# A change to a kernel

A Trainium2 kernel in raw Bass. Each change is traced through the code before it is run; then its result is given, and at the end why.

## The inputs

From the reference program:

~~~python
kernel_name = 'mk_xattn_seq_d1_seqx_r2_3674f1'
~~~

The reference program's inputs, by name, type and shape:

~~~text
x: float32 [16, 256, 2048]
ctx_4096: float32 [16, 256, 2048]
mask_Bx1x4096_ff1: float32 [16, 1, 2048]
L0_xattn_W_in: float32 [768, 256]
L0_xattn_b_in: float32 [768]
L0_xattn_W_out: float32 [256, 256]
L0_xattn_b_out: float32 [256]
~~~

## The kernel

This version passes the check below.

~~~python
from contextlib import ExitStack
import concourse.bass as bass
from concourse import mybir
F32 = mybir.dt.float32
F32R = mybir.dt.float32r
F16 = mybir.dt.float16
BF16 = mybir.dt.bfloat16
ALU = mybir.AluOpType
ACT = mybir.ActivationFunctionType
AX = mybir.AxisListType
P = 128
N, C, T = 16, 256, 2048
HEADS, CHUNK = 8, 64
DH = C // HEADS
G = C // P
UNIT = 512
STEP = 128
UB = T // UNIT
SB = T // STEP
SU = UNIT // STEP
MASKS = 5
CU = UNIT // CHUNK
QUARTER = P // 4
VS = 4
UNITS, STEPS = N * UB, N * SB
HI, LO = 0, 1
EPS = 1e-5
NEG = -1e9
SCALE = 1.0 / DH ** 0.5
NEG_ROWS = ((32, -51968.0), (2, -8585216.0), (1, -989855744.0))
assert 30 * NEG_ROWS[0][1] + NEG_ROWS[1][1] + NEG_ROWS[2][1] == NEG
W_Q, W_K, W_V, W_OUT = range(4)
W_ORDER = (W_K, W_Q, W_V, W_OUT)
FIRST = -12
LOOP_AT = 27
LOOPS = N - 3
LAST = STEPS + 16
class At:
    def __init__(self, b, i):
        self.b, self.i = b, i
        self.fixed = isinstance(b, int)
    def item(self, lag, period, per_batch, total):
        i = self.i - lag
        if i % period:
            return None
        n = i // period
        if self.fixed:
            return n if 0 <= self.b * per_batch + n < total else None
        assert 0 <= n and (LOOPS - 1) * per_batch + n < total
        return n
    def count(self, per_batch, n):
        return self.b * per_batch + n
def wait(eng, at, sem, per_batch, n, times=1):
    value = at.b * (per_batch * times) + n * times
    if at.fixed and value <= 0:
        return
    assert at.fixed or n > 0
    eng.wait_ge(sem, value)
def wait_all(eng, at, waits, registers):
    values = [(sem, at.b * (per_batch * times) + n * times) for sem, per_batch, n, times in waits]
    if at.fixed:
        values = [(sem, value) for sem, value in values if value > 0]
    else:
        assert all(n > 0 for _, _, n, _ in waits)
        for (sem, value), register in zip(values, registers):
            eng.reg_mov(register, value)
        values = [(sem, register) for (sem, _), register in zip(values, registers)]
    for sem, value in values:
        eng.wait_ge(sem, value)
def all_steps(eng, step):
    for i in range(FIRST, LAST):
        step(At(0, i))
def build(nc, x, ctx_in, masks, w_in, b_in, w_out, b_out, out):
    es = ExitStack()
    with es:
        def sb(name, shape, dt):
            return es.enter_context(nc.sbuf_tensor(name, shape, dt))
        def sem(name):
            return es.enter_context(nc.semaphore(name))
        es.enter_context(nc.allow_non_contiguous_dma(reason="bias vectors, once"))
        w_rows = sb("w_rows", [P, 4 * G, C], F32)
        w_t = sb("w_t", [P, 4 * G * G, P], F32)
        w_hi = sb("w_hi", [P, 4 * G * G, P], F32R)
        w_lo = sb("w_lo", [P, 4 * G * G, P], F32R)
        b_in_col = sb("b_in_col", [P, 3 * G], F32)
        b_out_col = sb("b_out_col", [P, G], F32)
        q_bias = sb("q_bias", [P, G], F32)
        y_bias = sb("y_bias", [P, G], F32)
        ident = sb("ident", [P, P], F32)
        neg_w = sb("neg_w", [P, CHUNK], BF16)
        minus_half, minus_one, eps = (sb(name, [P, G], F32) for name in ("minus_half", "minus_one", "eps"))
        ctx_raw = [sb(f"ctx_raw{i}", [P, G, UNIT], F32) for i in range(2)]
        ctx_hi = [sb(f"ctx_hi{i}", [P, G, UNIT], F32R) for i in range(2)]
        ctx_lo = [sb(f"ctx_lo{i}", [P, G, UNIT], F32R) for i in range(2)]
        x_sb = [sb(f"x_sb{i}", [P, G, UNIT], F32) for i in range(2)]
        mask = [sb(f"mask{i}", [P, UNIT], F32) for i in range(MASKS)]
        masked = [sb(f"masked{i}", [P, UNIT], BF16) for i in range(2)]
        q_sb = [sb(f"q_sb{i}", [P, G, 2, UNIT], F16) for i in range(2)]
        k_whole = [sb(f"k_whole{g}", [P, UNIT], F32) for g in range(G)]
        k_sb = [sb(f"k_sb{i}", [P, G, 2, UNIT], F16) for i in range(2)]
        v_sb = [sb(f"v_sb{i}", [P, 2, 2, C], F16) for i in range(VS)]
        row_max = [sb(f"row_max{i}", [P, 8], F32) for i in range(2)]
        row_sum = [sb(f"row_sum{i}", [P, 8], F32) for i in range(2)]
        row_inv = [sb(f"row_inv{i}", [P, 8], F32) for i in range(4)]
        probs = [sb(f"probs{i}", [P, 4 * P], F32) for i in range(4)]
        pt_hi = [sb(f"pt_hi{i}", [P, 4 * P], F16) for i in range(2)]
        pt_lo = [sb(f"pt_lo{i}", [P, 4 * P], F16) for i in range(2)]
        o_hi = [sb(f"o_hi{i}", [P, G, UNIT], F32R) for i in range(2)]
        o_lo = [sb(f"o_lo{i}", [P, G, UNIT], F32R) for i in range(2)]
        o_whole = [sb(f"o_whole{i}", [P, G, UNIT // 2], F32) for i in range(2)]
        y_sb = sb("y_sb", [P, UNIT], F32)
        z_sb = sb("z_sb", [P, UB, G, UNIT], F32)
        stats = sb("stats", [P, G, UB, 6], F32)
        mean_var = sb("mean_var", [P, G, 2], F32)
        var_eps = sb("var_eps", [P, G], F32)
        rstd = sb("rstd", [P, G], F32)
        shift = sb("shift", [P, G], F32)
        out_tiles = [w_rows[:, 4 * i:4 * i + 4, :].rearrange("p (g a) c -> p g (a c)", g=G) for i in range(UB // 2)]
        out_tiles += [w_t[:, 8 * i:8 * i + 8, :].rearrange("p (g a) c -> p g (a c)", g=G) for i in range(UB // 2)]
        def bank(name, banks=1):
            return es.enter_context(nc.psum_tensor(name, [P, banks * UNIT], F32))
        qk_bank = bank("qk_bank")
        vy_bank = bank("vy_bank")
        s_bank = bank("s_bank", 2)
        t_bank = [bank(f"t_bank{i}") for i in range(2)]
        o_bank = bank("o_bank", 2)
        w_loaded = [sem(f"w_loaded{k}") for k in range(4)]
        b_loaded, consts_ready, w_turned, w_copied, w_split, w_hi_done = (
            sem("b_loaded"), sem("consts_ready"), sem("w_turned"), sem("w_copied"), sem("w_split"), sem("w_hi_done"))
        q_bias_ready, y_bias_psum, y_bias_ready = sem("q_bias_ready"), sem("y_bias_psum"), sem("y_bias_ready")
        ident_zeroed, neg_zeroed = sem("ident_zeroed"), sem("neg_zeroed")
        ctx_loaded = [sem(f"ctx_loaded{i}") for i in range(2)]
        x_loaded = [sem(f"x_loaded{i}") for i in range(2)]
        mask_loaded = [sem(f"mask_loaded{i}") for i in range(MASKS)]
        stored = [sem(f"stored{i}") for i in range(UB)]
        ctx_hi_done, ctx_lo_done, masked_done = sem("ctx_hi_done"), sem("ctx_lo_done"), sem("masked_done")
        qk_proj, qk_hi_done = sem("qk_proj"), sem("qk_hi_done")
        k_lo_done, q_lo_done = sem("k_lo_done"), sem("q_lo_done")
        v_proj, v_hi_done, v_lo_done = sem("v_proj"), sem("v_hi_done"), sem("v_lo_done")
        scored, max_done, shifted, exp_done = sem("scored"), sem("max_done"), sem("shifted"), sem("exp_done")
        sum_done, inv_done, normed = sem("sum_done"), sem("inv_done"), sem("normed")
        turned, pt_hi_done = sem("turned"), sem("pt_hi_done")
        pt_lo_done = sem("pt_lo_done")
        attended, o_hi_done, o_lo_done = sem("attended"), sem("o_hi_done"), sem("o_lo_done")
        y_proj, y_masked, z_done = sem("y_proj"), sem("y_masked"), sem("z_done")
        aggregated, rstd_chain, rstd_done = sem("aggregated"), sem("rstd_chain"), sem("rstd_done")
        out_done = sem("out_done")
        def w_block(matrix, co, ci):
            return (matrix * G + co) * G + ci
        def scores_of(at, lag=0):
            return at.item(lag, 1, SB, STEPS)
        def qk_of(at, lag=0):
            return at.item(-5 + lag, 1, SB, UNITS * 4)
        def half_of(banks, i):
            return banks[:, UNIT * i:UNIT * (i + 1)]
        def qk_bank_of(j):
            return half_of(o_bank, j - 1) if j in (1, 2) else qk_bank[:, :]
        def v_of(at, lag=0):
            return at.item(-3 + lag, 2, SB // 2, UNITS * 2)
        def o_of(at, lag=0):
            return at.item(5 + lag, 2, SB // 2, UNITS * 2)
        def y_of(at, lag=0):
            return at.item(10 + lag, 2, SB // 2, UNITS * G)
        def first_unit(at, v):
            return at.fixed and at.b == 0 and v == 0
        def ctx_load_of(at):
            return at.item(-12, 4, UB, UNITS)
        def ctx_split_of(at, lag=0):
            return at.item(-7 + lag, 4, UB, UNITS)
        def mask_load_of(at):
            return at.item(-4, 4, UB, UNITS)
        def masked_of(at):
            return at.item(-2, 4, UB, UNITS)
        def x_load_of(at):
            return at.item(7, 4, UB, UNITS)
        def rstd_of(at):
            return at.item(26, SB, 1, N)
        def out_of(at, lag=0):
            for v in range(UB):
                n = at.item(27 + lag + v, SB, 1, N)
                if n is not None:
                    return n, v
            return None
        def turn_bank(k):
            return half_of(s_bank, k) if k < 2 else t_bank[k - 2][:, :]
        def o_halves():
            return o_bank[:, :].rearrange("p (c x) -> p c x", c=2)[:, :, 0:UNIT // 2] \
                .rearrange("p c (g s t) -> p (g s) c t", g=G, s=2)
        def o_tile(c, g, s):
            return half_of(o_bank, c)[:, (g * 2 + s) * CHUNK:(g * 2 + s + 1) * CHUNK]
        def s_rows():
            return s_bank[:, :].rearrange("p (b x) -> p b x", b=2)[:, :, 0:UNIT // 2] \
                .rearrange("p b (a k) -> p b a k", k=CHUNK)
        def by_row(tile):
            return tile[:, :].rearrange("p (b a) -> p b a", b=2)
        def v_part(w, part):
            return v_sb[w % VS][:, :, part, :]
        def v_bank():
            return vy_bank[:, :].rearrange("p (a c) -> p a c", a=2)
        block = es.enter_context(nc.Block())
        @block.sync
        def _(sp):
            ctx_v = ctx_in.rearrange("n (g p) t -> n p g t", p=P)
            x_v = x.rearrange("n (g p) t -> n p g t", p=P)
            out_v = out.rearrange("n (g p) t -> n g p t", p=P)
            def tokens(v):
                t0 = v % UB * UNIT
                return slice(t0, t0 + UNIT)
            def load_context(at):
                v = ctx_load_of(at)
                sp.dma_start(ctx_raw[v % 2][:, :, :], ctx_v[at.b + v // UB, :, :, tokens(v)]) \
                  .then_inc(ctx_loaded[v % 2], 16)
            for k, m in enumerate(W_ORDER):
                if m == W_OUT:
                    src = w_out.rearrange("(t p) c -> p t c", p=P)
                else:
                    src = w_in.rearrange("(m t p) c -> m p t c", p=P, t=G)[m, :, :, :]
                sp.dma_start(w_rows[:, m * G:(m + 1) * G, :], src).then_inc(w_loaded[k], 16)
                if k == 0:
                    load_context(At(0, FIRST))
            sp.dma_start(b_in_col[:, :], b_in.rearrange("(t p) -> p t", p=P)).then_inc(b_loaded, 16)
            sp.dma_start(b_out_col[:, :], b_out.rearrange("(t p) -> p t", p=P)).then_inc(b_loaded, 16)
            registers = [sp.alloc_register(f"wait{k}") for k in range(5)]
            def step(at):
                waits = []
                v_ctx, v_mask, v_x = ctx_load_of(at), mask_load_of(at), x_load_of(at)
                if v_ctx is not None:
                    waits.append((ctx_lo_done, UB * G, (v_ctx - 1) * G, 1))
                if v_mask is not None:
                    waits.append((y_masked, UB * G, (v_mask - MASKS + 1) * G, 1))
                if v_x is not None:
                    waits.append((z_done, UB * G, (v_x - 1) * G, 1))
                wait_all(sp, at, waits, registers)
                if v_ctx is not None and not first_unit(at, v_ctx):
                    load_context(at)
                if v_mask is not None:
                    v = v_mask
                    row = masks[at.b + v // UB, :, tokens(v)]
                    sp.dma_start(mask[v % MASKS][:, :], row.to_broadcast([P, UNIT])) \
                      .then_inc(mask_loaded[v % MASKS], 16)
                if v_x is not None:
                    v = v_x
                    sp.dma_start(x_sb[v % 2][:, :, :], x_v[at.b + v // UB, :, :, tokens(v)]) \
                      .then_inc(x_loaded[v % 2], 16)
                bv = out_of(at, 1)
                if bv is not None:
                    n, v = bv
                    wait(sp, at, out_done, UB * G, n * UB * G + (v + 1) * G)
                    sp.dma_start(out_v[at.b + n, :, :, tokens(v)].rearrange("g p t -> p g t"), out_tiles[v]) \
                      .then_inc(stored[v], 16)
            all_steps(sp, step)
            for s in stored:
                sp.wait_ge(s, 16 * N + 16)
        @block.gpsimd
        def _(pool):
            pool.memset(ident[:, :], 0.0).then_inc(ident_zeroed, 1)
            for tile, value in ((minus_half, -0.5), (minus_one, -1.0), (eps, EPS)):
                pool.memset(tile[:, :], value).then_inc(consts_ready, 1)
            pool.wait_ge(ident_zeroed, 1)
            pool.affine_select(out=ident[:, :], in_=ident[:, :], compare_op=ALU.not_equal, fill=1.0, base=0,
                               pattern=[[-1, P]], channel_multiplier=1).then_inc(consts_ready, 1)
            def step(at):
                y = y_of(at, 1)
                if y is not None:
                    v, g = y // G, y % G
                    wait(pool, at, y_masked, UB * G, y + 1)
                    if g == 0:
                        wait(pool, at, x_loaded[v % 2], UB // 2, v // 2 + 1, 16)
                    wait(pool, at, out_done, UB * G, y - UB * G + 1)
                    pool.tensor_tensor(z_sb[:, v % UB, g, :], y_sb[:, :], x_sb[v % 2][:, g, :], ALU.add) \
                        .then_inc(z_done, 1)
                j = qk_of(at, 1)
                if j is not None and j % 4 < G:
                    v, g = j // 4, j % 4
                    wait(pool, at, qk_hi_done, SB, j + 1)
                    pool.tensor_tensor(k_sb[v % 2][:, g, LO, :], k_whole[g][:, :], k_sb[v % 2][:, g, HI, :], ALU.subtract) \
                        .then_inc(k_lo_done, 1)
                r = scores_of(at, 1)
                if r is not None:
                    wait(pool, at, inv_done, SB, r + 1)
                    p3 = probs[r % 4][:, :].rearrange("p (a k) -> p a k", k=CHUNK)
                    inv = row_inv[r % 4][:, :].unsqueeze(2).to_broadcast([P, 8, CHUNK])
                    pool.tensor_tensor(p3, p3, inv, ALU.mult).then_inc(normed, 1)
                n = rstd_of(at)
                if n is not None:
                    wait(pool, at, aggregated, 1, n + 1)
                    wait(pool, at, out_done, UB * G, n * UB * G)
                    pool.tensor_tensor(var_eps[:, :], mean_var[:, :, 1], eps[:, :], ALU.add).then_inc(rstd_chain, 1)
                    wait(pool, at, rstd_chain, 1, n + 1)
                    pool.tensor_tensor(rstd[:, :], var_eps[:, :], minus_half[:, :], ALU.pow).then_inc(rstd_done, 1)
                    wait(pool, at, rstd_done, 3, 3 * n + 1)
                    pool.tensor_tensor(shift[:, :], mean_var[:, :, 0], rstd[:, :], ALU.mult).then_inc(rstd_done, 1)
                    wait(pool, at, rstd_done, 3, 3 * n + 2)
                    pool.tensor_tensor(shift[:, :], shift[:, :], minus_one[:, :], ALU.mult).then_inc(rstd_done, 1)
                h = o_of(at, 1)
                if h is not None:
                    v, cols = h // 2, slice(256 * (h % 2), 256 * (h % 2) + 256)
                    wait(pool, at, o_hi_done, SB // 2, h + 1)
                    pool.tensor_tensor(o_lo[v % 2][:, :, cols], o_whole[h % 2][:, :, :],
                                       o_hi[v % 2][:, :, cols].bitcast(F32), ALU.subtract).then_inc(o_lo_done, 1)
                v = ctx_split_of(at)
                if v is not None:
                    wait(pool, at, ctx_hi_done, UB, v + 1)
                    for ci in range(G if v else 1):
                        wait(pool, at, ctx_hi_done, UB, v + 1)
                        pool.tensor_tensor(ctx_lo[v % 2][:, ci, :], ctx_raw[v % 2][:, ci, :],
                                           ctx_hi[v % 2][:, ci, :].bitcast(F32), ALU.subtract).then_inc(ctx_lo_done, 1)
            all_steps(pool, step)
        @block.scalar
        def _(act):
            for s in stored:
                act.sem_inc(s, 16)
            def split_context(at):
                v = ctx_split_of(at)
                wait(act, at, ctx_loaded[v % 2], UB // 2, v // 2 + 1, 16)
                wait(act, at, v_proj, SB // 2, 2 * (v - 1))
                nc.scalar.activation(ctx_hi[v % 2][:, :, :], ctx_raw[v % 2][:, :, :], ACT.Copy) \
                    .then_inc(ctx_hi_done, 1)
            def copy_weights(order):
                m = W_ORDER[order]
                act.wait_ge(w_turned, order + 1)
                src = turn_bank(order).rearrange("p (a c) -> p a c", c=P)
                scale = SCALE if m == W_Q else 1.0
                nc.scalar.activation(w_hi[:, 4 * m:4 * m + 4, :], src, ACT.Copy, scale=scale).then_inc(w_hi_done, 1)
                nc.scalar.activation(w_t[:, 4 * m:4 * m + 4, :], src, ACT.Copy, scale=scale).then_inc(w_copied, 1)
            copy_weights(0)
            split_context(At(0, -7))
            copy_weights(1)
            act.wait_ge(b_loaded, 32)
            nc.scalar.mul(q_bias[:, :], b_in_col[:, 0:G], SCALE).then_inc(q_bias_ready, 1)
            act.wait_ge(q_bias_ready, 1)
            def step(at):
                w = v_of(at, 1)
                if w is not None:
                    wait(act, at, v_proj, SB // 2, w + 1)
                    wait(act, at, attended, SB, 2 * (w - VS) + 2)
                    nc.scalar.activation(v_part(w, HI), v_bank(), ACT.Copy).then_inc(v_hi_done, 1)
                v = ctx_split_of(at)
                if v is not None and not first_unit(at, v):
                    split_context(at)
                bv = out_of(at)
                if bv is not None:
                    n, v = bv
                    wait(act, at, rstd_done, 3, 3 * n + 3)
                    wait(act, at, stored[v], 1, n + 1, 16)
                    for g in range(G):
                        nc.scalar.activation(out_tiles[v][:, g, :], z_sb[:, v, g, :], ACT.Identity,
                                             bias=shift[:, g:g + 1], scale=rstd[:, g:g + 1]).then_inc(out_done, 1)
                r = scores_of(at, 3)
                if r is not None:
                    wait(act, at, turned, SB, r + 1)
                    wait(act, at, attended, SB, r - 1)
                    nc.scalar.activation(pt_hi[r % 2][:, :], t_bank[r % 2][:, :], ACT.Copy).then_inc(pt_hi_done, 1)
                h = o_of(at)
                if h is not None:
                    v, half = h // 2, h % 2
                    wait(act, at, attended, SB, 2 * h + 2)
                    wait(act, at, y_proj, UB * G, (v - 1) * G)
                    wait(act, at, o_lo_done, SB // 2, h - 1)
                    whole = o_whole[h % 2][:, :, :].rearrange("p g (s c t) -> p (g s) c t", c=2, t=CHUNK)
                    nc.scalar.activation(whole, o_halves(), ACT.Copy)
                    nc.scalar.activation(
                        o_hi[v % 2][:, :, 256 * half:256 * half + 256].rearrange("p g (s c t) -> p g s c t", c=2, t=CHUNK),
                        o_halves(), ACT.Copy).then_inc(o_hi_done, 1)
                r = scores_of(at)
                if r is not None:
                    wait(act, at, shifted, SB, r + 1)
                    nc.scalar.activation(probs[r % 4][:, :], probs[r % 4][:, :], ACT.Exp).then_inc(exp_done, 1)
                j = qk_of(at)
                if j is not None:
                    v, g = j // 4, j % 2
                    wait(act, at, qk_proj, SB, j + 1)
                    wait(act, at, scored, SB, (v - 1) * SU)
                    if j % 4 < G:
                        bias = b_in_col[:, G + g:G + g + 1]
                        wait(act, at, k_lo_done, UB * G, (v - 1) * G + g + 1)
                        nc.scalar.activation(k_whole[g][:, :], qk_bank_of(j), ACT.Identity, bias=bias)
                        nc.scalar.activation(k_sb[v % 2][:, g, HI, :], qk_bank_of(j), ACT.Identity, bias=bias) \
                            .then_inc(qk_hi_done, 1)
                    else:
                        nc.scalar.activation(q_sb[v % 2][:, g, HI, :], qk_bank_of(j), ACT.Identity,
                                             bias=q_bias[:, g:g + 1]).then_inc(qk_hi_done, 1)
                if at.i in (-4, -3):
                    copy_weights(at.i + 6)
            all_steps(act, step)
        @block.vector
        def _(dve):
            for k, (rows, part) in enumerate(NEG_ROWS):
                if k:
                    dve.wait_ge(neg_zeroed, 4 * k)
                for quarter in range(4):
                    first = QUARTER * quarter
                    dve.memset(neg_w[first:first + rows, :], part).then_inc(neg_zeroed, 1)
            def split_weights(k):
                m = W_ORDER[k]
                dve.wait_ge(w_copied, k + 1)
                dve.tensor_tensor(w_lo[:, 4 * m:4 * m + 4, :], w_t[:, 4 * m:4 * m + 4, :],
                                  w_hi[:, 4 * m:4 * m + 4, :].bitcast(F32), ALU.subtract).then_inc(w_split, 1)
            split_weights(0)
            dve.wait_ge(ctx_hi_done, 1)
            dve.tensor_tensor(ctx_lo[0][:, 1, :], ctx_raw[0][:, 1, :], ctx_hi[0][:, 1, :].bitcast(F32),
                              ALU.subtract).then_inc(ctx_lo_done, 1)
            split_weights(1)
            def step(at):
                y = y_of(at, 1)
                if y is not None:
                    v, g = y // G, y % G
                    wait(dve, at, y_proj, UB * G, y + 1)
                    if g == 0:
                        wait(dve, at, mask_loaded[v % MASKS], 0, v // MASKS + 1, 16)
                    wait(dve, at, z_done, UB * G, y)
                    if y == 0:
                        dve.wait_ge(y_bias_ready, 1)
                    dve.scalar_tensor_tensor(out=y_sb[:, :], in0=vy_bank[:, :], scalar=y_bias[:, g:g + 1],
                                             in1=mask[v % MASKS][:, :], op0=ALU.add, op1=ALU.mult).then_inc(y_masked, 1)
                r = scores_of(at)
                if r is not None:
                    wait(dve, at, scored, SB, r + 1)
                    dve.tensor_reduce(by_row(row_max[r % 2]), s_rows(), AX.X, ALU.max).then_inc(max_done, 1)
                w = v_of(at, 1)
                if w is not None:
                    wait(dve, at, v_hi_done, SB // 2, w + 1)
                    dve.tensor_tensor(v_part(w, LO), v_bank(), v_part(w, HI), ALU.subtract).then_inc(v_lo_done, 1)
                r = scores_of(at, 1)
                if r is not None:
                    p3 = probs[r % 4][:, :].rearrange("p (a k) -> p a k", k=CHUNK)
                    wait(dve, at, exp_done, SB, r + 1)
                    dve.tensor_reduce(row_sum[r % 2][:, :], p3, AX.X, ALU.add).then_inc(sum_done, 1)
                r = scores_of(at)
                if r is not None:
                    p4 = probs[r % 4][:, :].rearrange("p (b a k) -> p b a k", b=2, k=CHUNK)
                    wait(dve, at, max_done, SB, r + 1)
                    wait(dve, at, turned, SB, r - 3)
                    dve.tensor_tensor(p4, s_rows(), by_row(row_max[r % 2]).unsqueeze(3).to_broadcast([P, 2, 4, CHUNK]),
                                      ALU.subtract).then_inc(shifted, 1)
                r = scores_of(at, 1)
                if r is not None:
                    wait(dve, at, sum_done, SB, r + 1)
                    wait(dve, at, normed, SB, r - 3)
                    dve.reciprocal(row_inv[r % 4][:, :], row_sum[r % 2][:, :]).then_inc(inv_done, 1)
                r = scores_of(at, 3)
                if r is not None:
                    wait(dve, at, pt_hi_done, SB, r + 1)
                    dve.tensor_tensor(pt_lo[r % 2][:, :], t_bank[r % 2][:, :], pt_hi[r % 2][:, :], ALU.subtract) \
                       .then_inc(pt_lo_done, 1)
                j = qk_of(at)
                if j is not None and j % 4 >= G:
                    v, g = j // 4, j % 2
                    wait(dve, at, qk_hi_done, SB, j + 1)
                    dve.scalar_tensor_tensor(out=q_sb[v % 2][:, g, LO, :], in0=qk_bank_of(j), scalar=q_bias[:, g:g + 1],
                                             in1=q_sb[v % 2][:, g, HI, :], op0=ALU.add, op1=ALU.subtract) \
                       .then_inc(q_lo_done, 1)
                y = y_of(at, 2)
                if y is not None:
                    v, g = y // G, y % G
                    last = y % (UB * G) == UB * G - 1
                    wait(dve, at, z_done, UB * G, y + 1)
                    if last:
                        wait(dve, at, rstd_done, 3, 3 * (y // (UB * G)))
                    dve.bn_stats(stats[:, g, v % UB, :], z_sb[:, v % UB, g, :])
                    if last:
                        dve.drain()
                        for g in range(G):
                            ins = dve.bn_aggr(mean_var[:, g, :], stats[:, g, :, :])
                        ins.then_inc(aggregated, 1)
                if at.i in (-3, -2):
                    split_weights(at.i + 5)
                if at.i == 1:
                    dve.wait_ge(y_bias_psum, 1)
                    dve.tensor_tensor(y_bias[:, :], t_bank[1][:, 0:G], b_out_col[:, :], ALU.add) \
                       .then_inc(y_bias_ready, 1)
                v = masked_of(at)
                if v is not None:
                    wait(dve, at, mask_loaded[v % MASKS], 0, v // MASKS + 1, 16)
                    wait(dve, at, scored, SB, (v - 1) * SU)
                    dve.tensor_scalar(masked[v % 2][:, :], mask[v % MASKS][:, :], 0.0, 0.0, ALU.is_gt, ALU.is_equal) \
                       .then_inc(masked_done, 1)
            all_steps(dve, step)
        @block.tensor
        def _(pe):
            pe.wait_ge(consts_ready, 4)
            pe.wait_ge(neg_zeroed, 4 * len(NEG_ROWS))
            def turn_weights(k):
                m = W_ORDER[k]
                pe.wait_ge(w_loaded[k], 16)
                for co in range(G):
                    for ci in range(G):
                        block_of = slice((co * G + ci) * P, (co * G + ci + 1) * P)
                        ins = nc.tensor.transpose(turn_bank(k)[:, block_of],
                                                  w_rows[:, m * G + co, ci * P:(ci + 1) * P], ident[:, :])
                ins.then_inc(w_turned, 1)
            turn_weights(0)
            turn_weights(1)
            def project(dst, matrix, co, hi, lo, lo_parts=0):
                passes = [(w, a) for w, a in ((w_hi, hi), (w_lo, hi), (w_hi, lo))]
                for k, (w, a) in enumerate(passes):
                    if k == 2 and lo_parts:
                        pe.wait_ge(ctx_lo_done, lo_parts)
                    for ci in range(G):
                        ins = nc.tensor.matmul(dst, w[:, w_block(matrix, co, ci), :], a[:, ci, :],
                                               start=k == 0 and ci == 0, stop=k == 2 and ci == G - 1)
                return ins
            def step(at):
                r = scores_of(at)
                if r is not None:
                    v, q = r // SU, r % SU
                    if q == 0:
                        wait(pe, at, k_lo_done, UB * G, (v + 1) * G)
                        wait(pe, at, q_lo_done, UB * G, (v + 1) * G)
                        wait(pe, at, masked_done, UB, v + 1)
                    wait(pe, at, shifted, SB, r)
                    def scores(quarter):
                        up, side = 64 * (quarter % 2), quarter // 2
                        rows = slice(QUARTER * quarter, QUARTER * (quarter + 1))
                        dst = half_of(s_bank, side)[up:up + 64, 0:UNIT // 2].rearrange("p (g c k) -> p g c k", g=G, c=2)
                        return rows, dst, (QUARTER * quarter, up)
                    for quarter in range(4):
                        rows, dst, place = scores(quarter)
                        cols = masked[v % 2][rows, q * STEP:(q + 1) * STEP]
                        nc.tensor.matmul(dst.rearrange("p g c k -> p g (c k)"), neg_w[rows, :],
                                         cols.unsqueeze(1).to_broadcast([QUARTER, G, STEP]),
                                         start=True, stop=False, skip_group_check=True, tile_position=place)
                    for g in range(G):
                        for c in range(2):
                            chunk = slice((2 * q + c) * CHUNK, (2 * q + c + 1) * CHUNK)
                            for k, (a, b) in enumerate(((HI, HI), (HI, LO), (LO, HI))):
                                for quarter in range(4):
                                    rows, dst, place = scores(quarter)
                                    ins = nc.tensor.matmul(
                                        dst[:, g, c, :], q_sb[v % 2][rows, g, a, chunk], k_sb[v % 2][rows, g, b, chunk],
                                        start=False, stop=k == 2, skip_group_check=True, tile_position=place)
                    ins.then_inc(scored, 1)
                r = scores_of(at, 4)
                if r is not None:
                    q, w = r % SU, r // 2
                    wait(pe, at, pt_lo_done, SB, r + 1)
                    if r == 0:
                        wait(pe, at, q_lo_done, UB * G, 1)
                    if r % 2 == 0:
                        wait(pe, at, v_lo_done, SB // 2, w + 1)
                        wait(pe, at, o_hi_done, SB // 2, w)
                    for g in range(G):
                        for turn in range(2):
                            for k, (part, pt) in enumerate(((HI, pt_hi), (LO, pt_hi), (HI, pt_lo))):
                                for quarter in range(4):
                                    c, side, up = (quarter + turn) % 2, quarter // 2, quarter % 2
                                    rows = slice(64 * c, 64 * c + 64)
                                    head = slice(QUARTER * quarter, QUARTER * (quarter + 1))
                                    pcol = (side * G + g) * P + CHUNK * up
                                    ins = nc.tensor.matmul(
                                        o_tile(c, g, r % 2)[head, :],
                                        v_sb[w % VS][rows, r % 2, part, P * g + head.start:P * g + head.stop],
                                        pt[r % 2][rows, pcol:pcol + CHUNK],
                                        start=k == 0, stop=k == 2, tile_position=(64 * c, head.start))
                    ins.then_inc(attended, 1)
                r = scores_of(at, 3)
                if r is not None:
                    wait(pe, at, normed, SB, r + 1)
                    wait(pe, at, pt_lo_done, SB, r - 1)
                    if r == 1:
                        pe.wait_ge(y_bias_ready, 1)
                    for k in range(4):
                        ins = nc.tensor.transpose(t_bank[r % 2][:, k * P:(k + 1) * P],
                                                  probs[r % 4][:, k * P:(k + 1) * P], ident[:, :])
                    ins.then_inc(turned, 1)
                if at.i == 0:
                    pe.wait_ge(w_copied, 4)
                    pe.wait_ge(b_loaded, 32)
                    for co in range(G):
                        for ci in range(G):
                            ins = nc.tensor.matmul(t_bank[1][:, co:co + 1], w_t[:, w_block(3, co, ci), :],
                                                   b_in_col[:, 2 * G + ci:2 * G + ci + 1],
                                                   start=ci == 0, stop=ci == G - 1)
                    ins.then_inc(y_bias_psum, 1)
                j = qk_of(at)
                if j is not None:
                    v = j // 4
                    if j == 0:
                        pe.wait_ge(ctx_hi_done, 1)
                        pe.wait_ge(w_split, 1)
                    elif j == 2:
                        pe.wait_ge(w_split, 2)
                    elif j == 3:
                        wait(pe, at, qk_hi_done, SB, 1)
                    elif j % 4 == 0:
                        wait(pe, at, ctx_lo_done, UB * G, (v + 1) * G)
                        wait(pe, at, q_lo_done, UB * G, v * G)
                    elif j > 4:
                        if j % 4 <= G:
                            wait(pe, at, qk_hi_done, SB, j)
                        else:
                            wait(pe, at, q_lo_done, UB * G, v * G + 1)
                    project(qk_bank_of(j), 1 if j % 4 < G else 0, j % 2, ctx_hi[v % 2], ctx_lo[v % 2],
                            G if j == 0 else 0).then_inc(qk_proj, 1)
                    if j in (1, 2):
                        turn_weights(j + 1)
                w = v_of(at)
                if w is not None:
                    v, half = w // 2, w % 2
                    if w == 0:
                        pe.wait_ge(w_split, 3)
                    if at.fixed and at.count(SB // 2, w) <= 6:
                        wait(pe, at, v_lo_done, SB // 2, w)
                    else:
                        wait(pe, at, y_masked, UB * G, w - 6)
                    for a in range(2):
                        t0 = 256 * half + P * a
                        dst = vy_bank[:, C * a:C * a + C]
                        for k, (c, m) in enumerate(((ctx_hi, w_hi), (ctx_hi, w_lo), (ctx_lo, w_hi))):
                            for ci in range(G):
                                wv = m[:, w_block(2, 0, ci):w_block(2, 1, ci) + 1:G, :]
                                ins = nc.tensor.matmul(dst.rearrange("p (a c) -> p a c", a=G),
                                                       c[v % 2][:, ci, t0:t0 + P], wv,
                                                       start=k == 0 and ci == 0, stop=k == 2 and ci == G - 1)
                    ins.then_inc(v_proj, 1)
                y = y_of(at)
                if y is not None:
                    v, g = y // G, y % G
                    if y == 0:
                        pe.wait_ge(w_split, 4)
                    wait(pe, at, o_lo_done, SB // 2, 2 * v + 2)
                    if at.fixed:
                        pe.wait_ge(v_lo_done, min(at.count(SB // 2, y + 7), 2 * UNITS))
                        wait(pe, at, y_masked, UB * G, y)
                    else:
                        wait(pe, at, v_lo_done, SB // 2, y + 7)
                    project(vy_bank[:, :], 3, g, o_hi[v % 2], o_lo[v % 2]).then_inc(y_proj, 1)
            all_steps(pe, step)
_INS = ['x', 'ctx_4096', 'mask_Bx1x4096_ff1', 'L0_xattn_W_in', 'L0_xattn_b_in', 'L0_xattn_W_out', 'L0_xattn_b_out']
_OUTS = [((N, C, T), 'float32')]
def kernel(**inputs):
    import numpy as _np
    import concourse.bacc as _bacc
    from concourse import mybir as _mybir
    from concourse.bass_utils import run_bass_kernel_spmd as _run
    nc = _bacc.Bacc("TRN2", target_bir_lowering=False, num_devices=1)
    arrays, args = {}, []
    for name in _INS:
        a = _np.ascontiguousarray(inputs[name])
        arrays[f"in_{name}_dram"] = a
        args.append(nc.dram_tensor(f"in_{name}_dram", a.shape, _mybir.dt.from_np(a.dtype), kind="ExternalInput").ap())
    for i, (shape, dtype) in enumerate(_OUTS):
        dt = _mybir.dt.from_np(_np.dtype(dtype))
        args.append(nc.dram_tensor(f"out_{i}_dram", shape, dt, kind="ExternalOutput").ap())
    build(nc, *args)
    r = _run(nc, [arrays], core_ids=[0])
    got = tuple(r.results[0][f"out_{i}_dram"] for i in range(len(_OUTS)))
    return got[0]
~~~

## The check

Each version is built for the chip and then run in the instruction-level simulator with its race detector on. The run must end, and the outputs must be finite and agree with the reference within bounds. A version can fail by a data race, a semaphore race, a deadlock, NaN or inf, wrong values, a read of memory that it has not written, or a refusal by the build. The simulator fills memory that was never written with NaN and refuses most reads of bytes that still belong to an earlier tile.

## Change 1, to the kernel above

~~~diff
--- before.py
+++ after.py
@@ -119,10 +119,10 @@
         out_tiles += [w_t[:, 8 * i:8 * i + 8, :].rearrange("p (g a) c -> p g (a c)", g=G) for i in range(UB // 2)]
         def bank(name, banks=1):
             return es.enter_context(nc.psum_tensor(name, [P, banks * UNIT], F32))
-        qk_bank = bank("qk_bank")
+        qk_bank = [bank(f"qk_bank{i}") for i in range(2)]
         vy_bank = bank("vy_bank")
         s_bank = bank("s_bank", 2)
-        t_bank = [bank(f"t_bank{i}") for i in range(2)]
+        t_bank = bank("t_bank")
         o_bank = bank("o_bank", 2)
         w_loaded = [sem(f"w_loaded{k}") for k in range(4)]
         b_loaded, consts_ready, w_turned, w_copied, w_split, w_hi_done = (
@@ -154,7 +154,7 @@
         def half_of(banks, i):
             return banks[:, UNIT * i:UNIT * (i + 1)]
         def qk_bank_of(j):
-            return half_of(o_bank, j - 1) if j in (1, 2) else qk_bank[:, :]
+            return half_of(o_bank, j - 2) if j in (2, 3) else qk_bank[j % 2][:, :]
         def v_of(at, lag=0):
             return at.item(-3 + lag, 2, SB // 2, UNITS * 2)
         def o_of(at, lag=0):
@@ -182,7 +182,7 @@
                     return n, v
             return None
         def turn_bank(k):
-            return half_of(s_bank, k) if k < 2 else t_bank[k - 2][:, :]
+            return half_of(s_bank, k) if k < 2 else t_bank[:, :]
         def o_halves():
             return o_bank[:, :].rearrange("p (c x) -> p c x", c=2)[:, :, 0:UNIT // 2] \
                 .rearrange("p c (g s t) -> p (g s) c t", g=G, s=2)
@@ -350,7 +350,7 @@
                 if r is not None:
                     wait(act, at, turned, SB, r + 1)
                     wait(act, at, attended, SB, r - 1)
-                    nc.scalar.activation(pt_hi[r % 2][:, :], t_bank[r % 2][:, :], ACT.Copy).then_inc(pt_hi_done, 1)
+                    nc.scalar.activation(pt_hi[r % 2][:, :], t_bank[:, :], ACT.Copy).then_inc(pt_hi_done, 1)
                 h = o_of(at)
                 if h is not None:
                     v, half = h // 2, h % 2
@@ -413,6 +413,13 @@
                         dve.wait_ge(y_bias_ready, 1)
                     dve.scalar_tensor_tensor(out=y_sb[:, :], in0=vy_bank[:, :], scalar=y_bias[:, g:g + 1],
                                              in1=mask[v % MASKS][:, :], op0=ALU.add, op1=ALU.mult).then_inc(y_masked, 1)
+                j = qk_of(at, 1)
+                if j is not None and j % 4 >= G:
+                    v, g = j // 4, j % 2
+                    wait(dve, at, qk_hi_done, SB, j + 1)
+                    dve.scalar_tensor_tensor(out=q_sb[v % 2][:, g, LO, :], in0=qk_bank_of(j), scalar=q_bias[:, g:g + 1],
+                                             in1=q_sb[v % 2][:, g, HI, :], op0=ALU.add, op1=ALU.subtract) \
+                       .then_inc(q_lo_done, 1)
                 r = scores_of(at)
                 if r is not None:
                     wait(dve, at, scored, SB, r + 1)
@@ -441,15 +448,8 @@
                 r = scores_of(at, 3)
                 if r is not None:
                     wait(dve, at, pt_hi_done, SB, r + 1)
-                    dve.tensor_tensor(pt_lo[r % 2][:, :], t_bank[r % 2][:, :], pt_hi[r % 2][:, :], ALU.subtract) \
+                    dve.tensor_tensor(pt_lo[r % 2][:, :], t_bank[:, :], pt_hi[r % 2][:, :], ALU.subtract) \
                        .then_inc(pt_lo_done, 1)
-                j = qk_of(at)
-                if j is not None and j % 4 >= G:
-                    v, g = j // 4, j % 2
-                    wait(dve, at, qk_hi_done, SB, j + 1)
-                    dve.scalar_tensor_tensor(out=q_sb[v % 2][:, g, LO, :], in0=qk_bank_of(j), scalar=q_bias[:, g:g + 1],
-                                             in1=q_sb[v % 2][:, g, HI, :], op0=ALU.add, op1=ALU.subtract) \
-                       .then_inc(q_lo_done, 1)
                 y = y_of(at, 2)
                 if y is not None:
                     v, g = y // G, y % G
@@ -467,7 +467,7 @@
                     split_weights(at.i + 5)
                 if at.i == 1:
                     dve.wait_ge(y_bias_psum, 1)
-                    dve.tensor_tensor(y_bias[:, :], t_bank[1][:, 0:G], b_out_col[:, :], ALU.add) \
+                    dve.tensor_tensor(y_bias[:, :], t_bank[:, 0:G], b_out_col[:, :], ALU.add) \
                        .then_inc(y_bias_ready, 1)
                 v = masked_of(at)
                 if v is not None:
@@ -556,11 +556,11 @@
                 r = scores_of(at, 3)
                 if r is not None:
                     wait(pe, at, normed, SB, r + 1)
-                    wait(pe, at, pt_lo_done, SB, r - 1)
-                    if r == 1:
+                    wait(pe, at, pt_lo_done, SB, r)
+                    if r == 0:
                         pe.wait_ge(y_bias_ready, 1)
                     for k in range(4):
-                        ins = nc.tensor.transpose(t_bank[r % 2][:, k * P:(k + 1) * P],
+                        ins = nc.tensor.transpose(t_bank[:, k * P:(k + 1) * P],
                                                   probs[r % 4][:, k * P:(k + 1) * P], ident[:, :])
                     ins.then_inc(turned, 1)
                 if at.i == 0:
@@ -568,7 +568,7 @@
                     pe.wait_ge(b_loaded, 32)
                     for co in range(G):
                         for ci in range(G):
-                            ins = nc.tensor.matmul(t_bank[1][:, co:co + 1], w_t[:, w_block(3, co, ci), :],
+                            ins = nc.tensor.matmul(t_bank[:, co:co + 1], w_t[:, w_block(3, co, ci), :],
                                                    b_in_col[:, 2 * G + ci:2 * G + ci + 1],
                                                    start=ci == 0, stop=ci == G - 1)
                     ins.then_inc(y_bias_psum, 1)
@@ -580,16 +580,13 @@
                         pe.wait_ge(w_split, 1)
                     elif j == 2:
                         pe.wait_ge(w_split, 2)
-                    elif j == 3:
-                        wait(pe, at, qk_hi_done, SB, 1)
                     elif j % 4 == 0:
                         wait(pe, at, ctx_lo_done, UB * G, (v + 1) * G)
+                        wait(pe, at, q_lo_done, UB * G, v * G - 1)
+                    elif j % 4 == 1:
                         wait(pe, at, q_lo_done, UB * G, v * G)
-                    elif j > 4:
-                        if j % 4 <= G:
-                            wait(pe, at, qk_hi_done, SB, j)
-                        else:
-                            wait(pe, at, q_lo_done, UB * G, v * G + 1)
+                    else:
+                        wait(pe, at, qk_hi_done, SB, j - 1)
                     project(qk_bank_of(j), 1 if j % 4 < G else 0, j % 2, ctx_hi[v % 2], ctx_lo[v % 2],
                             G if j == 0 else 0).then_inc(qk_proj, 1)
                     if j in (1, 2):
~~~

### Trace

1. The diff, in order.
 - PSUM names: `qk_bank` becomes two one-bank tensors, and `t_bank` shrinks from two to one.
 - `qk_bank_of`: j = 2, 3 now use the `o_bank` halves; all other j use `qk_bank[j % 2]`.
 - `turn_bank`: k = 2 and k = 3 both return `t_bank`.
 - ACT `pt_hi` copy: reads the single `t_bank`.
 - DVE: the q_lo block moves from `qk_of(at)` late in the step to `qk_of(at, 1)` near its start.
 - DVE `pt_lo` and `y_bias` read the single `t_bank`.
 - PE transposes of probs: `pt_lo_done` wait goes from r - 1 to r; the `y_bias_ready` wait moves from r == 1 to r == 0.
 - PE bias matmul: writes `t_bank`.
 - PE projection waits: rewritten for j = 3, j % 4 == 0, j % 4 == 1 and the rest.

2. PSUM count. 2 (qk) + 1 (vy) + 2 (s) + 1 (t) + 2 (o) = 8 banks of 2 KiB. The Trainium skill gives 8 banks per partition, so this fits exactly, as before (1 + 1 + 2 + 2 + 2).

3. `qk_bank_of` at the start. j = 0 uses bank 0, j = 1 bank 1, j = 2 `o_bank` half 0, j = 3 half 1, j = 4 bank 0, j = 5 bank 1. None of the first four destinations collides, so j = 1 (q_lo value 0, skipped) and j = 2 need no bank wait. j = 3 takes the `else` branch and waits `qk_hi_done` >= 2. Does the first attention matmul overwrite `o_bank` while j = 3 is still being read? At r = 4 lag, r = 0, the printed wait asks only `q_lo_done` 1. But the scores of r = 0 earlier on PE, with q == 0, wait `q_lo_done` >= 2, which covers j = 2 and j = 3. Closed by that line.

4. `qk_bank` reuse later.
 - j = 4: `q_lo_done` >= 1*2-1 = 1. That DVE increment follows `qk_hi_done` >= 3, so ACT's reads of j = 0 are done.
 - j = 5: `q_lo_done` >= 2, which follows `qk_hi_done` >= 4 and so j = 1's reads.
 - j = 6: `qk_hi_done` >= 5, the readers of j = 4 (a k projection, ACT only).
 - j = 7: `qk_hi_done` >= 6, the readers of j = 5.
 - j = 8: `q_lo_done` >= 3, the DVE read of j = 6.
 - j = 9: `q_lo_done` >= 4, the DVE read of j = 7.
 - Last, unit 63: j = 252 asks 125, j = 253 asks 126, j = 254 asks `qk_hi_done` 253, j = 255 asks 254. The same pattern holds.

5. The delayed q_lo: can it stall in a ring? Unit v's last q projection is j = 4v+3 at PE step 4v-2. DVE takes it at step 4v-1, before scores and after the y work. PE needs it at step 4v. For j = 4v+4 (step 4v-1), PE needs q_lo 2(v+1)-1, from j = 4v+2, done by DVE at step 4v-1. That sits behind DVE's y mask of that step, whose `y_proj` comes from PE step 4v-2 at the latest. No cycle appears. j = 255 reaches DVE at step 251, inside the range to LAST.

6. Transposes into one `t_bank`. PE writes for r at step r + 3 wait `pt_lo_done` >= r. `pt_lo` of r-1 follows `pt_hi` of r-1, so both readers of the previous contents have finished. DVE increments it at step r + 2, and the attention block for r - 1 earlier in PE's step already asks the same value. For r = 0, the previous reader is the `y_bias` sum at DVE step 1, and `y_bias_ready` is now asked at r == 0, step 3. Ordered.

7. Bias matmul at step 0. It writes `t_bank[:, co:co+1]` after `pe.wait_ge(w_copied, 4)`. `copy_weights(3)` increments `w_copied` on its second activation, after its `w_hi` read on the same strict-FIFO queue; the count reaches 4 on completion of the last read. Closed.

8. `turn_bank(2)` and `turn_bank(3)`, now the same bank. Who turns and who copies?
 - PE: `if j in (1, 2): turn_weights(j + 1)`. j = i + 5, so `turn_weights(2)` is at step -4 and `turn_weights(3)` at step -3.
 - ACT: `if at.i in (-4, -3): copy_weights(at.i + 6)`, so `copy_weights(2)` closes step -4, after the two k activations of j = 1. It waits `w_turned` >= 3 and reads all of `t_bank` twice, incrementing `w_copied` to 3.
 - Is anything on PE between the two turns dependent on that third copy? At step -4, `v_of` gives i + 3 = -1, odd, so None. At step -3, j = 2 runs `pe.wait_ge(w_split, 2)`, then the projection into `o_bank`, then `turn_weights(3)`, whose only wait is `w_loaded[3]` >= 16.

9. Does `w_split` >= 2 imply `w_copied` >= 3? `split_weights(1)` on DVE runs before the loop and waits `w_copied` >= 2. `split_weights(2)`, which does wait 3, gives `w_split` 3. PE's wait for 3 is in the `w == 0` branch of `v_of`, printed after the j block, so it follows `turn_weights(3)`. `w_loaded[3]` is a DMA on the sync queue whose start in the printed prologue depends on no copy. No path from `copy_weights(2)` to the transposes of k = 3 remains.

10. Does time alone separate them? After `turn_weights(2)` PE has only six matmuls of 512 columns before the next transposes. ACT must start after `w_turned` 3 and run two activations of 512 columns, possibly behind the two for j = 1. An overlap is plausible, and in any case nothing orders the two. The PE write and ACT read touch the same bank and quadrants, which the Trainium skill lists as a `PSUM_COLLISION`; the V weights could also be replaced by W_out.

11. Weighing. The projection banks, the probs transposes and the bias matmul all close. The unordered reuse of `t_bank` by k = 3 against ACT's reads of k = 2 stands, on the first pass, before any output. A race detector should report PE's transpose write against ACT's copy; wrong values would come only later. The forecast is a data race.

Verdict before the run: it fails with a data race (chance of passing: 4 in 100).

### Result

The version failed with a data race.

~~~text
PsumBankConflict: PSUM bank conflict (core 0): Activation READ(t_bank) and the earlier PE WRITE(t_bank) both use PSUM bank 5, partitions 0-31, and nothing orders them: the earlier instruction is PE instruction #34 and engine Activation is only synchronized with PE instructions through #24.
Prior Instruction I-10879 :  PE Matmult out=[dt.float32@t_bank_set+384:[[512, 128], [1, 128]]] in=[dt.float32@ident_set:[[128, 128], [1, 128]], dt.float32@w_rows_set+1920:[[2048, 128], [1, 128]]] start_tensor_calc=True stop_tensor_calc=True is_transpose=True tile_size=(128, 128) tile_position=(0, 0)  update:S[w_turned]++1
Current Instruction I-2524 : ACT Activation wait:S[w_turned]>=3 out=[dt.float32r@w_hi_set+1024:[[2048, 128], [1, 512]]] in=[dt.float32@t_bank_set:[[512, 128], [1, 512]], 0, 1, 0] func=ActivationFunctionType.Copy  update:S[w_hi_done]++1
~~~

## Trying a fix

Steps 8 and 9 found this. PE #34, reading `w_rows_set+1920` (W_OUT), is the last transpose of `turn_weights(3)`; the `w_turned` >= 3 activation into `w_hi_set+1024` is `copy_weights(2)`, covered only through #24. PE needs `w_copied` >= 3 before the second turn.

~~~diff
--- before.py
+++ after.py
@@ -591,4 +591,6 @@
                             G if j == 0 else 0).then_inc(qk_proj, 1)
                     if j in (1, 2):
+                        if j == 2:
+                            pe.wait_ge(w_copied, 3)
                         turn_weights(j + 1)
                 w = v_of(at)
~~~

The third `w_copied` follows both reads of `t_bank` on ACT, so the W_OUT transposes come after them. `copy_weights(2)` needs only `w_turned` 3 and `qk_proj` 2, both issued earlier on PE, so no cycle forms; the fourth increment follows the new wait through `w_turned` 4. The bias matmul already waits for 4. The remaining risk is a hidden fault in the moved q_lo waits, whose counts close on recounting. Chance of passing: 94 in 100.

The patched version passed the check.

The run confirms that the `w_copied` >= 3 wait cures the fault, and it shows no second fault behind it; the patched version was not run on a chip. All of the change stays, but the W_OUT transposes can no longer overlap the V weights' copy. The forecast's "`copy_weights(2)` needs only `w_turned` 3 and `qk_proj` 2" is false: ACT's queue must also pass earlier waits such as `ctx_loaded` and `b_loaded`. Those two are fed by DMAs and close no cycle.

## Why change 1 failed

The deciding rule is that accesses by two engines to the same PSUM bank and quadrant must be ordered; it is in the message and on the Trainium skill's PSUM page. Here the PE write must come after ACT's reads, because those reads still need the V weights. Before the change, `t_bank[k - 2]` gave k = 2 and k = 3 separate banks, so no wait was needed. A chip would be exposed too: a collision error, or W_OUT copied as the V weights (not run).

The trace in hindsight. The forecast was right. Steps 8 and 9 decided it.

Step 5 is false in "from j = 4v+2, done by DVE at step 4v-1. That sits behind DVE's y mask of that step": with lag 1, j = i + 4, so DVE does it at step 4v-2, where `y_of(at, 1)` is None because 4v-2-11 is odd. The error does not touch the finding.

The patched version keeps the `qk_bank` layout, the delayed q_lo block and the single-bank probs transposes, so those doubts close as far as the check goes.

To carry over. When two PSUM banks are merged into one, list the start-up users of both as well as the steady-state ones, and for each later PE write find a wait that implies the earlier reader's completion count.
